# A change to a kernel

A Trainium2 kernel in raw Bass. Each change is traced through the code before it is run; then its result is given, and at the end why.

## The inputs

From the reference program:

~~~python
kernel_name = 'mk_adaln_d1_jaxref_r8_e789e4'
~~~

The reference program's inputs, by name, type and shape:

~~~text
L0_attn_hidden_states: float32 [8, 256, 256]
L0_attn_c_attn_w: float32 [256, 768]
L0_attn_c_attn_b: float32 [768]
L0_attn_c_proj_w: float32 [256, 256]
L0_attn_c_proj_b: float32 [256]
L0_attn_cam_gate: float32 [128]
L0_attn_cam_w0: float32 [1]
L0_attn_cam_w1: float32 [1]
L0_ffn_gate_weight: float32 [8, 256]
L0_ffn_gate_w: float32 [8, 176, 256]
L0_ffn_up_w: float32 [8, 176, 256]
L0_ffn_down_w: float32 [8, 256, 176]
L0_ffn_sh_gate_w: float32 [352, 256]
L0_ffn_sh_up_w: float32 [352, 256]
L0_ffn_sh_down_w: float32 [256, 352]
L0_c: float32 [8, 256]
L0_wmod: float32 [256, 1536]
~~~

## The kernel

This version passes the check below. Parts that the changes do not touch are left out, as marked.

~~~python
from contextlib import ExitStack
import numpy as np
import concourse.bass as bass
from concourse import mybir
ALU = mybir.AluOpType
ACT = mybir.ActivationFunctionType
F32 = mybir.dt.float32
F32R = mybir.dt.float32r
BF16 = mybir.dt.bfloat16
U32 = mybir.dt.uint32
I32 = mybir.dt.int32
AX = mybir.AxisListType
ds = bass.ds
P = 128
EPS = 1e-5
GUARD = 0.25
HEAD_DIM = 16
SCALE = float(HEAD_DIM) ** -0.5
LAYER_DEPTH = 0.5
META = 4
SKIP = 1 << 20
def adaln_block(nc, x_in, w_qkv, b_cols, w_proj, b_proj, gate_col, cam_w0, cam_w1,
                router_t, gu_t, down_t, sh_gu_t, sh_down_t, c_t, w_mod, out):
    B, S, D = x_in.shape
    NE = router_t.shape[1]
    F = down_t.shape[1]
    FS = sh_down_t.shape[0]
    KD = D // P
    TT = S // P
    T = B * S
    NPAIR = B // 2
    NT = (2 * T + NE * (P - 1)) // P
    REGION = T + P
    ROW = D + META
    FH = F // 2
    FT = [(f, min(P, FS - f)) for f in range(0, FS, P)]
    UNR = 3
    assert D == KD * P == 256 and S == TT * P == 256 and NT % UNR == 0 and F <= 256
    with ExitStack() as ctx:
        def sb(name, shape, dt=F32):
            return ctx.enter_context(nc.sbuf_tensor(name, shape, dt))
        def hilo(name, shape):
            return sb(name + "_hi", shape, F32R), sb(name + "_lo", shape, F32R)
        def sem(name):
            return ctx.enter_context(nc.semaphore(name))
# ... lines 46 to 100 left out
        s_h2_ready = sem("h2_ready")
        s_h2t_done = sem("h2t_done")
        s_h2_hi = sem("h2_hi")
        s_h2_lo = sem("h2_lo")
        s_lg_done = sem("lg_done")
        s_max2 = sem("max2")
        s_max1 = sem("max1")
# ... lines 108 to 131 left out
        s_h2_chain = sem("h2_chain")
        s_lg_copied = sem("lg_copied")
        s_rstd1 = sem("rstd1")
        s_rstd2 = sem("rstd2")
# ... lines 136 to 199 left out
        modrow = nc.dram_tensor("modrow", (B, 5 * D), F32, kind="Internal").ap()
        x1_dram = nc.dram_tensor("x1_dram", (B, S, D), F32, kind="Internal").ap()
        routed_in = nc.dram_tensor("routed_in", (NE * REGION, ROW), F32, kind="Internal").ap()
        routed_out = nc.dram_tensor("routed_out", (2 * T, D), F32, kind="Internal").ap()
        ident = sb("ident", [P, P])
        before = sb("before", [P, P], BF16)
# ... lines 206 to 213 left out
        lw = sb("lw", [P, 4])
        wrt = hilo("wrt", [P, KD, NE])
        wsgu = hilo("wsgu", [P, KD, 2 * FS])
        wsd = hilo("wsd", [P, len(FT), D])
        h2T = hilo("h2T", [P, KD, T])
        sacol = sb("sacol", [P, 2 * KD, B])
        h2all = sb("h2all", [P, B * TT, ROW])
        lgall = sb("lgall", [P, T])
        eps_t = sb("eps_t", [P, 2 * TT])
        minus_half = sb("minus_half", [P, 2 * TT])
# ... lines 224 to 227 left out
        def hilo_attention(name, shape):
            return tuple(attention_weights.enter_context(nc.sbuf_tensor(name + x, shape, F32R)) for x in ("_hi", "_lo"))
        wqkv = hilo_attention("wqkv", [P, KD, 3 * D])
        wproj = hilo_attention("wproj", [P, KD, D])
        psum = [ctx.enter_context(nc.psum_tensor(f"bank{i}", [P, 512], F32)) for i in range(8)]
        def parts(t, *idx):
            return t[0][idx], t[1][idx]
        def mm3(pe, out_ap, l, r, start, stop):
            pe.matmul(out_ap, l[1], r[0], start=start, stop=False)
            pe.matmul(out_ap, l[0], r[1], start=False, stop=False)
            return pe.matmul(out_ap, l[0], r[0], start=False, stop=stop)
        with ExitStack() as early:
            def tb(name, shape, dt=F32):
                return early.enter_context(nc.sbuf_tensor(name, shape, dt))
# ... lines 242 to 254 left out
            def staged(name):
                return stage[:, spans[name][0]:spans[name][1]]
            with nc.Block() as block:
# ... lines 258 to 298 left out
                def _(act):
# ... lines 300 to 312 left out
                    act.activation(wqkv[0][:, :, D:3 * D], q3[:, :, D:3 * D], ACT.Copy).then_inc(s_whi, 1)
                    for src, name, dst in ((s_wproj_in, "proj", wproj), (s_wrt_in, "rt", wrt), (s_wsgu_in, "sgu", wsgu)):
                        act.wait_ge(src, 16)
                        act.activation(dst[0][:], staged(name).rearrange("p (k n) -> p k n", k=KD),
# ... lines 317 to 322 left out
                def _(dve):
# ... lines 324 to 375 left out
                    dve.tensor_scalar(sacol[:, KD:2 * KD, :], mt[:, KD:2 * KD, :], 1.0, None, ALU.add).then_inc(s_sacol_ready, 1)
                    for n, (name, dst) in enumerate((("proj", wproj), ("rt", wrt), ("sgu", wsgu))):
                        dve.wait_ge(s_whi, 3 + n)
                        dve.tensor_tensor(dst[1][:], staged(name).rearrange("p (k n) -> p k n", k=KD),
# ... lines 380 to 405 left out
        with ExitStack() as attention:
            def tb(name, shape, dt=F32):
                return attention.enter_context(nc.sbuf_tensor(name, shape, dt))
            def two(name, shape, dt=F32):
                return [tb(f"{name}{u}", shape, dt) for u in range(2)]
            def two_hilo(name, shape):
                return [(tb(f"{name}{u}_hi", shape, F32R), tb(f"{name}{u}_lo", shape, F32R)) for u in range(2)]
# ... lines 413 to 417 left out
            QT = two_hilo("QT", [P, KD, S])
            KT = two_hilo("KT", [P, KD, S])
            VV = two_hilo("VV", [P, TT, D])
# ... lines 421 to 423 left out
            PT = two_hilo("PT", [P, KD, S])
# ... lines 425 to 436 left out
            rl = two("rl", [P, 2, TT])
            Sb, TR, CO, QK = psum[0:2], psum[2:4], psum[4:6], psum[6:8]
            def bank(t, a=2):
                return t[:, :].rearrange("p (a n) -> p a n", a=a)
            wq_ = lambda k, m: parts(wqkv, slice(None), k, slice(m * P, (m + 1) * P))
            def pe_xt(pe, b, u):
                pe.wait_ge(s_xn_ready, b + 1)
                for d in range(KD):
                    for t in range(TT):
                        last = pe.transpose(TR[u][:, d * S + t * P:d * S + (t + 1) * P],
                                            xa[u][:, t, d * P:(d + 1) * P], ident[:])
                last.then_inc(s_xt_done, 1)
            def pe_qk(pe, b, u):
                pe.wait_ge(s_h_lo, b + 1)
                if u == 1:
                    pe.wait_ge(s_qk_hi, b)
                    pe.wait_ge(s_qk_lo, b)
                for half, dst in enumerate(QK):
                    for m in range(KD):
                        for k in range(KD):
                            last = mm3(pe, dst[:, m * S:(m + 1) * S], wq_(k, half * KD + m),
                                       parts(hT[u], slice(None), k), k == 0, k == KD - 1)
                    last.then_inc(s_qk_done, 1)
            def pe_v(pe, b, u):
                for t in range(TT):
                    for k in range(KD):
                        last = mm3(pe, QK[u][:, t * D:(t + 1) * D],
                                   parts(hT[u], slice(None), k, slice(t * P, (t + 1) * P)),
                                   parts(wqkv, slice(None), k, slice(2 * D, 3 * D)), k == 0, k == KD - 1)
                last.then_inc(s_v_done, 1)
            def pe_scores(pe, b, u, second):
                if second:
                    pe.wait_ge(s_qp_hi, b + 1)
                    pe.wait_ge(s_qp_lo, b + 1)
                else:
                    pe.wait_ge(s_qk_hi, b + 1)
                    pe.wait_ge(s_qk_lo, b + 1)
                ks = KD if second else 1
                for t in range(TT):
                    for k in range(ks):
                        last = mm3(pe, Sb[u][:, t * S:(t + 1) * S],
                                   parts(QT[u], slice(None), k, slice(t * P, (t + 1) * P)),
                                   parts(KT[u], slice(None), k), k == 0, k == ks - 1)
                last.then_inc(s_s2_done if second else s_s1_done, 1)
            def pe_pt(pe, b, u, second):
                pe.wait_ge(s_exp2 if second else s_norm1, b + 1)
                for k in range(TT):
                    for t in range(TT):
                        last = pe.transpose(TR[u][:, k * S + t * P:k * S + (t + 1) * P],
                                            pr[u][:, t, k * P:(k + 1) * P], ident[:])
                last.then_inc(s_pt2_done if second else s_pt1_done, 1)
            def pe_ctx(pe, b, u, second):
                if second:
                    pe.wait_ge(s_pt2_hi, b + 1)
                    pe.wait_ge(s_pt2_lo, b + 1)
                else:
                    pe.wait_ge(s_pt1_hi, b + 1)
                    pe.wait_ge(s_pt1_lo, b + 1)
                    pe.wait_ge(s_v_hi, b + 1)
                    pe.wait_ge(s_v_lo, b + 1)
                for m in range(KD if second else 1):
                    for k in range(TT):
                        last = mm3(pe, CO[u][:, m * S:(m + 1) * S],
                                   parts(VV[u], slice(None), k, slice(m * P, (m + 1) * P)),
                                   parts(PT[u], slice(None), k), k == 0, k == TT - 1)
                last.then_inc(s_c2_done if second else s_c1_done, 1)
            def pe_out(pe, b, u):
                pe.wait_ge(s_ctx_hi, b + 1)
                pe.wait_ge(s_ctx_lo, b + 1)
                for t in range(TT):
                    for m in range(KD):
                        last = mm3(pe, CO[u][:, t * D:(t + 1) * D],
                                   parts(PT[u], slice(None), m, slice(t * P, (t + 1) * P)),
                                   parts(wproj, slice(None), m), m == 0, m == KD - 1)
                last.then_inc(s_o_done, 1)
            def pe_h2t(pe, b, u):
                pe.wait_ge(s_h2_ready, b + 1)
                for d in range(KD):
                    for t in range(TT):
                        last = pe.transpose(TR[u][:, d * S + t * P:d * S + (t + 1) * P],
                                            h2[u][:, t, d * P:(d + 1) * P], ident[:])
                last.then_inc(s_h2t_done, 1)
            def pe_logits(pe, b, u):
                pe.wait_ge(s_h2_hi, b + 1)
                pe.wait_ge(s_h2_lo, b + 1)
                for k in range(KD):
                    last = mm3(pe, Sb[u][0:NE, 0:S], parts(wrt, slice(None), k),
                               parts(h2T, slice(None), k, ds(b * S, S)), k == 0, k == KD - 1)
                last.then_inc(s_lg_done, 1)
            def act_exp(act, b, u, second):
                act.wait_ge(s_max2 if second else s_max1, b + 1)
                i = int(second)
                for t in range(TT):
                    last = act.activation(pr[u][:, t, :], Sb[u][:, t * S:(t + 1) * S], ACT.Exp,
                                          bias=nm[u][:, i, t:t + 1], accum_out=ls[u][:, i, t:t + 1])
                last.then_inc(s_exp2 if second else s_exp1, 1)
            def act_norm(act, b, u):
                act.wait_ge(s_rl1, b + 1)
                for t in range(TT):
                    last = act.activation(pr[u][:, t, :], pr[u][:, t, :], ACT.Copy, scale=rl[u][:, 0, t:t + 1])
                last.then_inc(s_norm1, 1)
            def act_copy(act, ready, b, dst, src, done):
                act.wait_ge(ready, b + 1)
                act.activation(dst, src, ACT.Copy).then_inc(done, 1)
            def act_h(act, b, u):
                act.wait_ge(s_xt_done, b + 1)
                for d in range(KD):
                    last = act.activation(ht[u][:, d, :], TR[u][:, d * S:(d + 1) * S], ACT.Identity,
                                          scale=sacol[:, KD + d, ds(b, 1)], bias=sacol[:, d, ds(b, 1)])
                last.then_inc(s_ht_ready, 1)
            def act_qk(act, b, u):
                for half, dst in enumerate((QT, KT)):
                    act.wait_ge(s_qk_done, 2 * b + 1 + half)
                    for m in range(KD):
                        last = act.activation(dst[u][0][:, m, :], QK[half][:, m * S:(m + 1) * S], ACT.Identity,
                                              bias=cols[:, half * KD + m:half * KD + m + 1])
                last.then_inc(s_qk_hi, 1)
            def act_tanh(act, b, u):
                act.wait_ge(s_c1_done, b + 1)
                act.activation(th[u][:], CO[u][:, 0:S], ACT.Tanh, scale=cols[:, 3 * KD:3 * KD + 1],
                               bias=cols[:, 3 * KD + 1:3 * KD + 2]).then_inc(s_tanh_done, 1)
            def act_ctx(act, b, u):
                act.wait_ge(s_c2_done, b + 1)
                act.activation(PT[u][0][:], bank(CO[u]), ACT.Copy).then_inc(s_ctx_hi, 1)
            def dve_max(dve, b, u, second):
                dve.wait_ge(s_s2_done if second else s_s1_done, b + 1)
                dve.tensor_reduce(nm[u][:, int(second), :], bank(Sb[u]), AX.X, ALU.max,
                                  negate=True).then_inc(s_max2 if second else s_max1, 1)
            def dve_rl(dve, b, u, second):
                i = int(second)
                dve.wait_ge(s_exp2 if second else s_exp1, b + 1)
                dve.reciprocal(rl[u][:, i, :], ls[u][:, i, :]).then_inc(s_rl2 if second else s_rl1, 1)
            def dve_lo(dve, ready, b, src, hi, lo, done):
                dve.wait_ge(ready, b + 1)
                dve.tensor_tensor(lo, src, hi.bitcast(F32), ALU.subtract).then_inc(done, 1)
            def dve_h(dve, b, u):
                dve.wait_ge(s_ht_ready, b + 1)
                dve.tensor_copy(hT[u][0][:], ht[u][:]).then_inc(s_h_hi, 1)
                dve.wait_ge(s_h_hi, b + 1)
                dve.tensor_tensor(hT[u][1][:], ht[u][:], hT[u][0][:].bitcast(F32), ALU.subtract).then_inc(s_h_lo, 1)
            def biased_lo(dve, dst, src, bias, m):
                return dve.scalar_tensor_tensor(dst[1][:, m, :], src[:, m * S:(m + 1) * S], bias,
                                                dst[0][:, m, :].bitcast(F32), ALU.add, ALU.subtract)
            def dve_qk(dve, b, u):
                dve.wait_ge(s_qk_hi, b + 1)
                for half, dst in enumerate((QT, KT)):
                    for m in range(KD):
                        last = biased_lo(dve, dst[u], QK[half], cols[:, half * KD + m:half * KD + m + 1], m)
                last.then_inc(s_qk_lo, 1)
            def dve_qp(dve, b, u):
                dve.wait_ge(s_tanh_done, b + 1)
                dve.wait_ge(s_qf_ready, b + 1)
                dve.scalar_tensor_tensor(qf[u][:], th[u][:], lw[:, 3:4], qf[u][:], ALU.mult, ALU.add).then_inc(s_qp_ready, 1)
            def dve_x1(dve, b, u):
                dve.wait_ge(s_o_done, b + 1)
                dve.wait_ge(s_rl2, b + 1)
                dve.wait_ge((s_mb0_in, s_mb1_in)[u], 8 * (b - u + 2))
                for t in range(TT):
                    last = dve.scalar_tensor_tensor(yb[u][:, t, :], CO[u][:, t * D:(t + 1) * D], rl[u][:, 1, t:t + 1],
                                                    mb[u][:, 0, :], ALU.mult, ALU.mult)
                last.then_inc(s_y_ready, 1)
            def dve_stats(dve, p, src, bst, mv, spare, stats, var, ready):
                for u in range(2):
                    dve.wait_ge(*ready(u))
                    for t in range(TT):
                        last = dve.bn_stats(bst[:, u * TT + t, :], src[u][:, t, :])
                last.then_inc(stats, 1)
                dve.wait_ge(stats, 2 * p + 1)
                dve.memset(spare[:], 0.0).then_inc(stats, 1)
                for j in range(2 * TT):
                    last = dve.bn_aggr(mv[:, j, :], bst[:, j, :])
                last.then_inc(var, 1)
            def dve_ln1_stats(dve, p):
                dve_stats(dve, p, xa, bst1, mv1, spare1, s_stats1, s_var1, lambda u: ((s_xa0_in, s_xa1_in)[u], 16 * (p + 1)))
            def dve_ln2_stats(dve, p):
                dve_stats(dve, p, xr, bst2, mv2, spare2, s_stats2, s_var2, lambda u: (s_x1_ready, 2 * p + 1 + u))
            def dve_normalise(dve, p, rstd, src, dst, mv, rs, done):
                dve.wait_ge(rstd, 2 * p + 2)
                for u in range(2):
                    for t in range(TT):
                        j = u * TT + t
                        last = dve.tensor_scalar(dst[u][:, t, :], src[u][:, t, :], mv[:, j, 0:1], rs[:, j:j + 1],
                                                 ALU.subtract, ALU.mult)
                    last.then_inc(done, 1)
            def pool_xg(pool, b, u):
                pool.wait_ge((s_xr0_in, s_xr1_in)[u], 8 * (b - u + 2))
                pool.wait_ge((s_mb0_in, s_mb1_in)[u], 8 * (b - u + 2))
                pool.tensor_tensor(xr[u][:], xr[u][:], mb[u][:, 1:2, :].to_broadcast([P, TT, D]), ALU.add).then_inc(s_xg_ready, 1)
            def pool_rstd(pool, p, var, mv, rs, rstd):
                pool.wait_ge(var, p + 1)
                pool.tensor_tensor(rs[:], mv[:, :, 1], eps_t[:], ALU.add).then_inc(rstd, 1)
                pool.wait_ge(rstd, 2 * p + 1)
                pool.tensor_tensor(rs[:], rs[:], minus_half[:], ALU.pow).then_inc(rstd, 1)
            def pool_qf(pool, b, u):
                pool.wait_ge(s_qk_lo, b + 1)
                pool.tensor_tensor(qf[u][:], QT[u][0][:, 0, :].bitcast(F32), QT[u][1][:, 0, :].bitcast(F32),
                                   ALU.add).then_inc(s_qf_ready, 1)
            def pool_x1(pool, b, u):
                pool.wait_ge(s_xg_ready, b + 1)
                pool.wait_ge(s_y_ready, b + 1)
                pool.tensor_tensor(xr[u][:], xr[u][:], yb[u][:], ALU.add).then_inc(s_x1_ready, 1)
            def pool_h2(pool, b, u):
                pool.wait_ge(s_xn2_ready, b + 1)
                if not (type(b) is int and b < 2):
                    pool.wait_ge((s_h2c0, s_h2c1)[u], 8 * (b - u))
                pool.tensor_tensor(h2[u][:], yb[u][:], mb[u][:, 2:3, :].to_broadcast([P, TT, D]), ALU.mult).then_inc(s_h2_chain, 1)
                pool.wait_ge(s_h2_chain, b + 1)
                pool.tensor_tensor(h2[u][:], h2[u][:], mb[u][:, 3:4, :].to_broadcast([P, TT, D]), ALU.add).then_inc(s_h2_ready, 1)
            def pair_of(p):
                return ((2 * p, 0), (2 * p + 1, 1))
            def pe_front(pe, p):
                for b, u in pair_of(p):
                    pe_xt(pe, b, u)
                for b, u in pair_of(p):
                    pe_qk(pe, b, u)
            def pe_turn(pe, p, post, front):
                for b, u in pair_of(p):
                    pe_scores(pe, b, u, False)
                for b, u in pair_of(p):
                    pe_v(pe, b, u)
                for b, u in pair_of(p):
                    pe_pt(pe, b, u, False)
                for b, u in pair_of(p):
                    pe_ctx(pe, b, u, False)
                if front:
                    for b, u in pair_of(p + 1):
                        pe_xt(pe, b, u)
                for b, u in pair_of(p):
                    pe_scores(pe, b, u, True)
                if front:
                    pe_qk(pe, 2 * p + 2, 0)
                for b, u in pair_of(p):
                    pe_pt(pe, b, u, True)
                for b, u in pair_of(p):
                    pe_ctx(pe, b, u, True)
                if front:
                    pe_qk(pe, 2 * p + 3, 1)
                if post:
                    for b, u in pair_of(p - 1):
                        pe_h2t(pe, b, u)
                pe_out(pe, 2 * p, 0)
                if post:
                    for b, u in pair_of(p - 1):
                        pe_logits(pe, b, u)
                pe_out(pe, 2 * p + 1, 1)
                if post:
                    pe.wait_ge(s_lg_copied, 2 * p)
            def act_turn(act, p, post, front):
                for b, u in pair_of(p):
                    act_exp(act, b, u, False)
                act_norm(act, 2 * p, 0)
                act_copy(act, s_v_done, 2 * p, VV[0][0][:], bank(QK[0]), s_v_hi)
                act_norm(act, 2 * p + 1, 1)
                act_copy(act, s_pt1_done, 2 * p, PT[0][0][:], bank(TR[0]), s_pt1_hi)
                act_copy(act, s_v_done, 2 * p + 1, VV[1][0][:], bank(QK[1]), s_v_hi)
                act_copy(act, s_pt1_done, 2 * p + 1, PT[1][0][:], bank(TR[1]), s_pt1_hi)
                for b, u in pair_of(p):
                    act_tanh(act, b, u)
                for b, u in pair_of(p):
                    act_copy(act, s_qp_ready, b, QT[u][0][:, 0, :], qf[u][:], s_qp_hi)
                if front:
                    for b, u in pair_of(p + 1):
                        act_h(act, b, u)
                for b, u in pair_of(p):
                    act_exp(act, b, u, True)
                for b, u in pair_of(p):
                    act_copy(act, s_pt2_done, b, PT[u][0][:], bank(TR[u]), s_pt2_hi)
                if front:
                    act_qk(act, 2 * p + 2, 0)
                for b, u in pair_of(p):
                    act_ctx(act, b, u)
                if front:
                    act_qk(act, 2 * p + 3, 1)
                if post:
                    act_post(act, p - 1)
            def act_post(act, p):
                for b, u in pair_of(p):
                    act_copy(act, s_h2t_done, b, h2T[0][:, :, ds(b * S, S)], bank(TR[u]), s_h2_hi)
                for b, u in pair_of(p):
                    act_copy(act, s_lg_done, b, lgall[0:NE, ds(b * S, S)], Sb[u][0:NE, 0:S], s_lg_copied)
            def dve_turn(dve, p, post, front):
                for b, u in pair_of(p):
                    dve_max(dve, b, u, False)
                if front:
                    dve_ln1_stats(dve, p + 1)
                for b, u in pair_of(p):
                    dve_rl(dve, b, u, False)
                for b, u in pair_of(p):
                    dve_lo(dve, s_v_hi, b, bank(QK[u]), VV[u][0][:], VV[u][1][:], s_v_lo)
                    dve_lo(dve, s_pt1_hi, b, bank(TR[u]), PT[u][0][:], PT[u][1][:], s_pt1_lo)
                if front:
                    dve_normalise(dve, p + 1, s_rstd1, xa, xa, mv1, rs1, s_xn_ready)
                for b, u in pair_of(p):
                    dve_qp(dve, b, u)
                for b, u in pair_of(p):
                    dve_lo(dve, s_qp_hi, b, qf[u][:], QT[u][0][:, 0, :], QT[u][1][:, 0, :], s_qp_lo)
                if front:
                    dve_h(dve, 2 * p + 2, 0)
                for b, u in pair_of(p):
                    dve_max(dve, b, u, True)
                if post:
                    dve_ln2_stats(dve, p - 1)
                if front:
                    dve_h(dve, 2 * p + 3, 1)
                for b, u in pair_of(p):
                    dve_rl(dve, b, u, True)
                for b, u in pair_of(p):
                    dve_lo(dve, s_pt2_hi, b, bank(TR[u]), PT[u][0][:], PT[u][1][:], s_pt2_lo)
                if post:
                    dve_normalise(dve, p - 1, s_rstd2, xr, yb, mv2, rs2, s_xn2_ready)
                if front:
                    dve_qk(dve, 2 * p + 2, 0)
                for b, u in pair_of(p):
                    dve_lo(dve, s_ctx_hi, b, bank(CO[u]), PT[u][0][:], PT[u][1][:], s_ctx_lo)
                if front:
                    dve_qk(dve, 2 * p + 3, 1)
                if post:
                    dve_h2_lo(dve, p - 1)
                for b, u in pair_of(p):
                    dve_x1(dve, b, u)
            def dve_h2_lo(dve, p):
                for b, u in pair_of(p):
                    dve_lo(dve, s_h2_hi, b, bank(TR[u]), h2T[0][:, :, ds(b * S, S)], h2T[1][:, :, ds(b * S, S)], s_h2_lo)
            def pool_turn(pool, p, post, front):
                if front:
                    pool_rstd(pool, p + 1, s_var1, mv1, rs1, s_rstd1)
                if post:
                    pool_rstd(pool, p - 1, s_var2, mv2, rs2, s_rstd2)
                    for b, u in pair_of(p - 1):
                        pool_h2(pool, b, u)
                if front:
                    pool_qf(pool, 2 * p + 2, 0)
                    pool_qf(pool, 2 * p + 3, 1)
                for b, u in pair_of(p):
                    pool_xg(pool, b, u)
                for b, u in pair_of(p):
                    pool_x1(pool, b, u)
            def sp_front(sp, p):
                for b, u in pair_of(p):
                    if not (type(p) is int and p == 0):
                        sp.wait_ge(s_xt_done, b - 1)
                    sp.dma_start(xa[u][:], x_in[ds(b, 1)].rearrange("o (t p) d -> p (o t) d", p=P)).then_inc((s_xa0_in, s_xa1_in)[u], 16)
            def sp_mid(sp, p, first):
                for b, u in pair_of(p):
                    if not first:
                        sp.wait_ge(s_h2_ready, b - 1)
                    sp.dma_start(mb[u][:], modrow[ds(b, 1), 0:4 * D].to_broadcast([P, 4 * D]).rearrange("p (j d) -> p j d", d=D)).then_inc((s_mb0_in, s_mb1_in)[u], 16)
                    if not first:
                        sp.wait_ge((s_x1_out0, s_x1_out1)[u], 8 * (b - u))
                    sp.dma_start(xr[u][:], x_in[ds(b, 1)].rearrange("o (t p) d -> p (o t) d", p=P)).then_inc((s_xr0_in, s_xr1_in)[u], 16)
            def sp_store(sp, p):
                for b, u in pair_of(p):
                    sp.wait_ge(s_x1_ready, b + 1)
                    sp.dma_start(x1_dram[ds(b, 1)].rearrange("o (t p) d -> p (o t) d", p=P), xr[u][:]).then_inc((s_x1_out0, s_x1_out1)[u], 16)
            def sp_keep(sp, p):
                for b, u in pair_of(p):
                    sp.wait_ge(s_h2_ready, b + 1)
                    sp.dma_start(h2all[:, ds(b * TT, TT), 0:D], h2[u][:]).then_inc((s_h2c0, s_h2c1)[u], 16)
            with nc.Block() as block:
                @block.sync
                def _(sp):
                    sp_front(sp, 0)
                    sp_front(sp, 1)
                    sp_mid(sp, 0, True)
                    with sp.Fori(1, NPAIR - 1) as p:
                        sp_front(sp, p + 1)
                        sp_store(sp, p - 1)
                        sp_mid(sp, p, False)
                        sp_keep(sp, p - 1)
                    p = NPAIR - 1
                    sp_store(sp, p - 1)
                    sp_mid(sp, p, False)
                    sp_keep(sp, p - 1)
                    sp_store(sp, p)
                    sp_keep(sp, p)
                    for x in (s_x1_out0, s_x1_out1, s_h2c0, s_h2c1):
                        sp.wait_ge(x, 16 * NPAIR)
                @block.gpsimd
                def _(pool):
                    pool_rstd(pool, 0, s_var1, mv1, rs1, s_rstd1)
                    for b, u in pair_of(0):
                        pool_qf(pool, b, u)
                    pool_turn(pool, 0, False, True)
                    with pool.Fori(1, NPAIR - 1) as p:
                        pool_turn(pool, p, True, True)
                    p = NPAIR - 1
                    pool_turn(pool, p, True, False)
                    pool_rstd(pool, p, s_var2, mv2, rs2, s_rstd2)
                    for b, u in pair_of(p):
                        pool_h2(pool, b, u)
                @block.scalar
                def _(act):
                    for b, u in pair_of(0):
                        act_h(act, b, u)
                    for b, u in pair_of(0):
                        act_qk(act, b, u)
                    act_turn(act, 0, False, True)
                    with act.Fori(1, NPAIR - 1) as p:
                        act_turn(act, p, True, True)
                    act_turn(act, NPAIR - 1, True, False)
                    act_post(act, NPAIR - 1)
                @block.vector
                def _(dve):
                    dve_ln1_stats(dve, 0)
                    dve_normalise(dve, 0, s_rstd1, xa, xa, mv1, rs1, s_xn_ready)
                    for b, u in pair_of(0):
                        dve_h(dve, b, u)
                    for b, u in pair_of(0):
                        dve_qk(dve, b, u)
                    dve_turn(dve, 0, False, True)
                    with dve.Fori(1, NPAIR - 1) as p:
                        dve_turn(dve, p, True, True)
                    dve_turn(dve, NPAIR - 1, True, False)
                    p = NPAIR - 1
                    dve_ln2_stats(dve, p)
                    dve_normalise(dve, p, s_rstd2, xr, yb, mv2, rs2, s_xn2_ready)
                    dve_h2_lo(dve, p)
                @block.tensor
                def _(pe):
                    pe_front(pe, 0)
                    pe_turn(pe, 0, False, True)
                    with pe.Fori(1, NPAIR - 1) as p:
                        pe_turn(pe, p, True, True)
                    pe_turn(pe, NPAIR - 1, True, False)
                    p = NPAIR - 1
                    for b, u in pair_of(p):
                        pe_h2t(pe, b, u)
                    for b, u in pair_of(p):
                        pe_logits(pe, b, u)
        attention_weights.close()
        with ExitStack() as ffn:
            def tb(name, shape, dt=F32):
                return ffn.enter_context(nc.sbuf_tensor(name, shape, dt))
            def ring(name, n, shape, dt=F32):
                return [tb(f"{name}{r}", shape, dt) for r in range(n)]
            def ring_hilo(name, n, shape):
                return [(tb(f"{name}{r}_hi", shape, F32R), tb(f"{name}{r}_lo", shape, F32R)) for r in range(n)]
            W1 = KD * 2 * F
            wgu = (tb("wgu_hi", [P, KD, NE * 2 * F], F32R), tb("wgu_lo", [P, KD, NE * 2 * F], F32R))
            wdn = (tb("wdn_hi", [FH, 2, NE * D], F32R), tb("wdn_lo", [FH, 2, NE * D], F32R))
            wstage = ring("wstage", 2, [P, W1 + 2 * D])
            res = tb("res", [P, B, TT, D])
            gball = lgall[:].rearrange("p (b o d) -> p b o d", b=B, o=1)
            x1b = ring("x1b", 2, [P, TT, D])
            sact = ring("sact", 2, [P, S])
            aact = ring("aact", 2, [P, S])
            aT = ring_hilo("aT", 2, [P, len(FT), S])
            og = ring("og", 2, [P, TT, D])
            xt_in = ring("xt_in", 4, [P, ROW])
            eT = [tuple(h[:, 0, q * S:(q + 1) * S].rearrange("p (k n) -> p k n", k=KD) for h in h2T) for q in range(4)]
            avT = [tuple(h[0:FH, 1, q * S:(q + 1) * S].rearrange("p (k n) -> p k n", k=2) for h in h2T) for q in range(2)]
            sg = [wstage[q][:, 0:F] for q in range(2)]
            av = [wstage[q][:, F:2 * F] for q in range(2)]
            yo = [wstage[q % 2][:, 2 * F + q // 2 * D:2 * F + (q // 2 + 1) * D] for q in range(4)]
            second = ring("second", 2, [P, 1])
            wt = ring("wt", 2, [P, 1])
            dest = ring("dest", 4, [P, 1], U32)
            NR = T // P
            NG = NE // 2
            taken = [0]
            def scratch(*shape):
                n = int(np.prod(shape))
                at = B // 2 * TT * D + taken[0]
                taken[0] += n
                flat = res[:].rearrange("p b t d -> p (b t d)")[:, at:at + n]
                names = "abc"[:len(shape)]
                return flat.rearrange(f"p ({' '.join(names)}) -> p {' '.join(names)}", **dict(zip(names, shape)))
            r_sc = scratch(NR, NE)
            r_mx = scratch(NR)
            r_gm = scratch(NR, NG)
            r_gt, r_eq = (lgall[:, i * NR * NE * NE:(i + 1) * NR * NE * NE].rearrange("p (t j i) -> p t j i", j=NE, i=NE)
                          for i in range(2))
            r_grank = scratch(NR, NG)
            r_rank = scratch(NR, NE)
            r_sel = scratch(2, NR, NE)
            r_both = scratch(NR, NE // 2).bitcast(BF16)
            r_pos = scratch(NR, NE)
            r_tmp = scratch(2, NR, NE)
            r_slot = scratch(2, NR)
            slot_u = tb("slot_u", [P, 2, NR], U32)
            r_w = scratch(2, NR)
            r_at = scratch(2, NR)
            r_cnt = scratch(NE)
            r_last = scratch(NE)
            r_end = scratch(NE, T // P)
# ... lines 922 to 926 left out
            def gu_stage(r):
                return wstage[r][:, 0:W1].rearrange("p (k n) -> p k n", k=KD)
            def dn_stage(r):
                return wstage[r][0:FH, W1:].rearrange("p (j n) -> p j n", j=2)
            def bank2(t, n=256):
                return t[:, 0:2 * n].rearrange("p (a n) -> p a n", a=2)
            GUb = [psum[0:3], psum[3:6]]
            DN = psum[6:8]
            XTb, EGU, ATb, EDN = psum[0:2], psum[2:4], psum[4:6], psum[6:8]
            LOG = psum[6][:, 0:NR * NE]
            RNK = psum[7][:, 0:NR * NE]
            TOT = psum[7][:, NR * NE:(NR + 1) * NE]
            def pe_logits_t(pe):
                for j in range(NR):
                    last = pe.transpose(LOG[:, j * NE:(j + 1) * NE], lgall[0:NE, j * P:(j + 1) * P], ident[0:NE, 0:NE])
                last.then_inc(s_lt_done, 1)
            def pe_rank(pe):
                pe.wait_ge(s_both_ready, 1)
                pe.matmul(RNK, before[:], r_both.rearrange("p t e -> p (t e)"), start=True, stop=False)
                for j in range(NR - 1):
                    pe.matmul(RNK[:, (j + 1) * NE:].rearrange("p (t e) -> p t e", e=NE), ones[:],
                              r_both[:, j:j + 1, :].to_broadcast([P, NR - 1 - j, NE]), start=False, stop=(j == NR - 2))
                for j in range(NR):
                    last = pe.matmul(TOT, ones[:], r_both[:, j, :], start=(j == 0), stop=(j == NR - 1))
                last.then_inc(s_rank_done, 1)
            def dve_route_scores(dve):
                dve.wait_ge(s_lt_done, 1)
                L = LOG.rearrange("p (t e) -> p t e", e=NE)
                dve.tensor_reduce(r_mx, L, AX.X, ALU.max).then_inc(s_rt_a, 1)
                dve.wait_ge(s_rt_a, 1)
                dve.tensor_tensor(r_sc, L, r_mx.unsqueeze(2).to_broadcast([P, NR, NE]), ALU.subtract).then_inc(s_rt_a, 1)
            def act_route(act):
                act.wait_ge(s_rt_a, 2)
                act.activation(r_sc, r_sc, ACT.Exp).then_inc(s_rt_exp, 1)
            def dve_route_select(dve):
                k = [0]
                def done(ins):
                    ins.then_inc(s_rt_b, 1)
                    k[0] += 1
                    return k[0]
# ... lines 967 to 1015 left out
                def done(ins):
                    ins.then_inc(s_rt_c, 1)
                    k[0] += 1
                    return k[0]
# ... lines 1020 to 1037 left out
                def done(ins):
                    ins.then_inc(s_tab, 1)
                    k[0] += 1
                    return k[0]
# ... lines 1042 to 1078 left out
            def pool_scatter(pool):
                pool.wait_ge(s_slots_ready, 1)
                for j in range(NR):
                    for i in range(2):
                        pool.indirect_dma_start(
                            out=routed_in, out_offset=bass.IndirectOffsetOnAxis(slot_u[:, i, j:j + 1], 0),
                            in_=h2all[:, j, :], in_offset=None).then_inc(s_scattered, 16)
            def sp_weights(sp, e, r):
                if 2 <= e < 2 + NEP:
                    sp.wait_ge(s_split_pool, e - 1)
                elif e >= 2 + NEP:
                    sp.wait_ge(s_split_dve, e - 1 - NEP)
                sp.dma_start(gu_stage(r), gu_t[:, ds(e, 1), :].rearrange("(k p) o n -> p k (o n)", p=P)).then_inc((s_est0_in, s_est1_in)[r], 16)
                sp.dma_start(dn_stage(r), down_t[ds(e, 1)].rearrange("o (j p) n -> p (o j) n", p=FH)).then_inc((s_est0_in, s_est1_in)[r], 16)
            def act_weights(act, e, r):
                act.wait_ge((s_est0_in, s_est1_in)[r], 16 * (e - r) + 32)
                act.activation(wgu[0][:, :, ds(e * (2 * F), 2 * F)], gu_stage(r), ACT.Copy)
                act.activation(wdn[0][:, :, ds(e * D, D)], dn_stage(r), ACT.Copy).then_inc(s_ew_hi, 1)
            NEP = 3
            def lo_gu(eng, e, r):
                eng.wait_ge(s_ew_hi, e + 1)
                return eng.tensor_tensor(wgu[1][:, :, ds(e * (2 * F), 2 * F)], gu_stage(r),
                                         wgu[0][:, :, ds(e * (2 * F), 2 * F)].bitcast(F32), ALU.subtract)
            def lo_dn(eng, e, r):
                return eng.tensor_tensor(wdn[1][:, :, ds(e * D, D)], dn_stage(r),
                                         wdn[0][:, :, ds(e * D, D)].bitcast(F32), ALU.subtract)
            def pool_weights(pool, e, r):
                lo_gu(pool, e, r)
                lo_dn(pool, e, r).then_inc(s_split_pool, 1)
            def sp_shared(sp, b, u, first):
                if not first:
                    sp.wait_ge(s_res_ready, b - 1)
                sp.dma_start(x1b[u][:], x1_dram[ds(b, 1)].rearrange("o (t p) d -> p (o t) d", p=P)).then_inc((s_x1b0_in, s_x1b1_in)[u], 16)
            def pe_shared_up(pe, b, u, first):
                if not first:
                    pe.wait_ge(s_act_mul, len(FT) * (b - 1))
                for j, (f, m) in enumerate(FT):
                    for g in range(2):
                        for k in range(KD):
                            last = mm3(pe, GUb[u][j][0:m, g * S:(g + 1) * S],
                                       parts(wsgu, slice(None), k, slice(g * FS + f, g * FS + f + m)),
                                       parts(h2T, slice(None), k, ds(b * S, S)), k == 0, k == KD - 1)
                    last.then_inc(s_shgu_done, 1)
            def SJ(u, j):
                return (u * len(FT) + j) % 2
            def act_shared(act, b, u):
                def hi(j):
                    f, m = FT[j]
                    act.wait_ge(s_act_mul, b * len(FT) + j + 1)
                    act.activation(aT[u][0][0:m, j, :], aact[SJ(u, j)][0:m, :], ACT.Copy).then_inc(s_a_hi, 1)
# ... lines 1129 to 1138 left out
                def lo(j):
                    f, m = FT[j]
                    dve.wait_ge(s_a_hi, b * len(FT) + j + 1)
                    dve.tensor_tensor(aT[u][1][0:m, j, :], aact[SJ(u, j)][0:m, :], aT[u][0][0:m, j, :].bitcast(F32),
                                      ALU.subtract).then_inc(s_a_lo, 1)
# ... lines 1144 to 1161 left out
            def pe_shared_down(pe, b, u, first):
                if not first:
                    pe.wait_ge(s_og_ready, b - 1)
                pe.wait_ge(s_a_lo, len(FT) * (b + 1))
                for t in range(TT):
                    for j, (f, m) in enumerate(FT):
                        last = mm3(pe, DN[u][:, t * D:(t + 1) * D],
                                   parts(aT[u], slice(0, m), j, slice(t * P, (t + 1) * P)),
                                   parts(wsd, slice(0, m), j), j == 0, j == len(FT) - 1)
                last.then_inc(s_shdn_done, 1)
            def dve_shared_scale(dve, b, u):
                dve.wait_ge(s_shdn_done, b + 1)
                dve.wait_ge(s_gb_in, 16)
                dve.wait_ge((s_x1b0_in, s_x1b1_in)[u], 8 * (b - u + 2))
                dve.tensor_tensor(og[u][:], bank2(DN[u]), gball[:, ds(b, 1)].rearrange("p b o d -> p (b o) d").to_broadcast([P, TT, D]),
                                  ALU.mult).then_inc(s_og_ready, 1)
            def dve_shared_add(dve, b, u):
                dve.wait_ge(s_og_ready, b + 1)
                dve.tensor_tensor(res[:, ds(b, 1)].rearrange("p o t d -> p (o t) d"), og[u][:], x1b[u][:], ALU.add).then_inc(s_res_ready, 1)
            def sp_tile(sp, t, r, first):
                sp.wait_ge(s_table_ready, 1)
                row = sp.value_load(tile_u[0:1, 1, ds(t, 1)], min_val=0, max_val=NE * REGION - P)
                if not first:
                    sp.wait_ge(s_pad_out, 16 * NE)
                    sp.wait_ge(s_ea_ready, t - 3)
                sp.dma_start(xt_in[r][:], routed_in[ds(row, P), :]).then_inc(tile_sems[r], 16)
            tile_sems = [s_tile0_in, s_tile1_in, s_tile2_in, s_tile3_in]
            out_sems = [s_tile0_out, s_tile1_out, s_tile2_out, s_tile3_out]
            def tile_wait(t, r):
                return 4 * (t - r) + 16
            def pe_tile_in(pe, t, r):
                pe.wait_ge(tile_sems[r], tile_wait(t, r))
                for d in range(KD):
                    last = pe.transpose(XTb[r % 2][:, d * P:(d + 1) * P], xt_in[r][:, d * P:(d + 1) * P], ident[:])
                last.then_inc(s_ext_done, 1)
            def pe_expert(pe, experts, t, r):
                pe.wait_ge(s_table_ready, 1)
                pe.reg_load(experts[r], tile_u[0:1, 0, ds(t, 1)])
            def expert_of(pe, experts, r):
                return pe.snap(experts[r], min_val=0, max_val=NE - 1)
            def pe_tile_up(pe, experts, t, r):
                e = expert_of(pe, experts, r)
                pe.wait_ge(s_ex_lo, t + 1)
                for k in range(KD):
                    last = mm3(pe, EGU[r % 2][:, 0:2 * F], parts(eT[r], slice(None), k),
                               parts(wgu, slice(None), k, ds(e * (2 * F), 2 * F)), k == 0, k == KD - 1)
                last.then_inc(s_egu_done, 1)
            def pe_tile_act(pe, t, r):
                pe.wait_ge(s_ea_ready, t + 1)
                for j in range(2):
                    last = pe.transpose(ATb[r % 2][0:FH, j * P:(j + 1) * P], av[r % 2][:, j * FH:(j + 1) * FH], ident[:])
                last.then_inc(s_eat_done, 1)
            def pe_tile_down(pe, experts, t, r):
                e = expert_of(pe, experts, r)
                pe.wait_ge(s_ea_lo, t + 1)
                for j in range(2):
                    last = mm3(pe, EDN[r % 2][:, 0:D], parts(avT[r % 2], slice(None), j),
                               parts(wdn, slice(None), j, ds(e * D, D)), j == 0, j == 1)
                last.then_inc(s_edn_done, 1)
            def act_tile_in(act, t, r):
                act.wait_ge(s_ext_done, t + 1)
                act.activation(eT[r][0], bank2(XTb[r % 2], P), ACT.Copy).then_inc(s_ex_hi, 1)
            def act_tile_silu(act, t, r):
                act.wait_ge(s_egu_done, t + 1)
                act.activation(sg[r % 2], EGU[r % 2][:, 0:F], ACT.Silu).then_inc(s_esilu, 1)
            def act_tile_act(act, t, r):
                act.wait_ge(s_eat_done, t + 1)
                act.activation(avT[r % 2][0], bank2(ATb[r % 2], P)[0:FH], ACT.Copy).then_inc(s_ea_hi, 1)
            def act_tile_out(act, t, r, first):
                act.wait_ge(s_edn_done, t + 1)
                if not first:
                    act.wait_ge(out_sems[r], 4 * (t - r))
                act.activation(yo[r], EDN[r % 2][:, 0:D], ACT.Copy).then_inc(s_ey_ready, 1)
            def dve_tile_in(dve, t, r):
                dve.wait_ge(s_ex_hi, t + 1)
                dve.tensor_tensor(eT[r][1], bank2(XTb[r % 2], P), eT[r][0].bitcast(F32), ALU.subtract).then_inc(s_ex_lo, 1)
            def dve_tile_meta(dve, t, r):
                q = r % 2
                dve.wait_ge(tile_sems[r], tile_wait(t, r))
                if not (type(t) is int and t < 4):
                    dve.wait_ge(out_sems[r], 4 * (t - r))
                dve.tensor_tensor(second[q][:], xt_in[r][:, D + 2:D + 3], eid_f[:, ds(t, 1)], ALU.not_equal).then_inc(s_esecond, 1)
                dve.wait_ge(s_esecond, t + 1)
                dve.scalar_tensor_tensor(wt[q][:], xt_in[r][:, D + 1:D + 2], second[q][:, 0:1], xt_in[r][:, D:D + 1],
                                         ALU.mult, ALU.add)
                dve.scalar_tensor_tensor(dest[r][:], second[q][:], float(T), xt_in[r][:, D + 3:D + 4],
                                         ALU.mult, ALU.add).then_inc(s_emeta, 1)
            def dve_tile_act(dve, t, r):
                q = r % 2
                dve.wait_ge(s_emeta, t + 1)
                dve.wait_ge(s_esilu, t + 1)
                dve.scalar_tensor_tensor(av[q], sg[q], wt[q][:, 0:1], EGU[q][:, F:2 * F],
                                         ALU.mult, ALU.mult).then_inc(s_ea_ready, 1)
            def dve_tile_lo(dve, t, r):
                q = r % 2
                dve.wait_ge(s_ea_hi, t + 1)
                dve.tensor_tensor(avT[q][1], bank2(ATb[q], P)[0:FH], avT[q][0].bitcast(F32), ALU.subtract).then_inc(s_ea_lo, 1)
            def pool_tile(pool, t, r):
                pool.wait_ge(s_emeta, t + 1)
                pool.wait_ge(s_ey_ready, t + 1)
                pool.indirect_dma_start(out=routed_out, out_offset=bass.IndirectOffsetOnAxis(dest[r][:, 0:1], 0),
                                        in_=yo[r], in_offset=None,
                                        bounds_check=2 * T - 1, oob_is_err=False).then_inc(out_sems[r], 16)
            def steps(eng, one):
                for t in range(4):
                    one(t, t, t >= 1, True, True)
                with eng.Fori(1, (NT - 3) // 4) as i:
                    for v in range(4):
                        one(4 * i + v, v, True, True, True)
                for t in range(NT - 3, NT):
                    one(t, t % 4, True, t < NT - 1, False)
            LASTT = NT - 1
# ... lines 1274 to 1276 left out
            def on_pool(b):
                return b % 4 == 3
            def fin_count(b, step):
                return 3 * sum(on_pool(c) == on_pool(b) for c in range(b)) + step
            def final(eng, b, fin):
                eng.wait_ge(y_sems[b], 32)
                eng.tensor_tensor(y_all[0][:, b], y_all[0][:, b], y_all[1][:, b], ALU.add).then_inc(fin, 1)
                eng.wait_ge(fin, fin_count(b, 1))
                eng.tensor_tensor(y_all[0][:, b], y_all[0][:, b], gball[:, b].to_broadcast([P, TT, D]), ALU.mult).then_inc(fin, 1)
                eng.wait_ge(fin, fin_count(b, 2))
                eng.tensor_tensor(res[:, b], res[:, b], y_all[0][:, b], ALU.add).then_inc(fin, 1)
            with nc.Block() as block:
                @block.sync
                def _(sp):
# ... lines 1291 to 1295 left out
                    def padding(e):
                        sp.wait_ge(s_pad_written, 2)
                        sp.wait_ge(s_pad_ready, 1)
                        row = sp.value_load(pad_u[0:1, e:e + 1], min_val=0, max_val=NE * REGION - P)
                        sp.dma_start(routed_in[ds(row, P), :], pad[:]).then_inc(s_pad_out, 16)
                    for b in range(2, B):
                        sp_weights(sp, b, b % 2)
# ... lines 1303 to 1325 left out
                def _(pool):
                    pool.memset(pad[:], 0.0).then_inc(s_pad_written, 1)
                    pool.wait_ge(s_pad_written, 1)
                    pool.memset(pad[:, D + META - 1:D + META], float(SKIP)).then_inc(s_pad_written, 1)
                    for e in range(NEP):
                        pool_weights(pool, e, e % 2)
                    pool_scatter(pool)
                    for t in range(NT):
                        pool_tile(pool, t, t % 4)
                    for b in range(B):
                        if on_pool(b):
                            final(pool, b, s_fin_pool)
# ... lines 1338 to 1347 left out
                    def one(t, r, back, up, ahead):
                        if up:
                            act_tile_silu(act, t + 1, (r + 1) % 4)
                        if ahead:
                            act_tile_in(act, t + 3, (r + 3) % 4)
                        act_tile_act(act, t, r)
                        if back:
                            act_tile_out(act, t - 1, (r - 1) % 4, type(t) is int and t < 5)
# ... lines 1356 to 1374 left out
                    def one(t, r, back, up, ahead):
                        if up:
                            dve_tile_meta(dve, t + 1, (r + 1) % 4)
                            dve_tile_act(dve, t + 1, (r + 1) % 4)
                        if ahead:
                            dve_tile_in(dve, t + 3, (r + 3) % 4)
                        dve_tile_lo(dve, t, r)
# ... lines 1382 to 1408 left out
                    def one(t, r, back, up, ahead):
                        if up:
                            pe_tile_up(pe, experts, t + 1, (r + 1) % 4)
                        if not (type(t) is int and t >= NT - 2):
                            pe_expert(pe, experts, t + 2, (r + 2) % 4)
                        if ahead:
                            pe_tile_in(pe, t + 3, (r + 3) % 4)
                        pe_tile_act(pe, t, r)
                        if back:
                            pe_tile_down(pe, experts, t - 1, (r - 1) % 4)
# ... lines 1419 to 1429 left out
def kernel(L0_attn_hidden_states, L0_attn_c_attn_w, L0_attn_c_attn_b, L0_attn_c_proj_w, L0_attn_c_proj_b,
# ... lines 1431 to 1434 left out
    def lay(a):
        return np.ascontiguousarray(a)
# ... lines 1437 to 1455 left out
    args = [nc.dram_tensor(n, a.shape, mybir.dt.from_np(a.dtype), kind="ExternalInput").ap() for n, a in arrays.items()]
    out = nc.dram_tensor("out", arrays["x"].shape, F32, kind="ExternalOutput").ap()
# ... lines 1458 to 1461 left out
~~~

## The check

Each version is built for the chip and then run in the instruction-level simulator with its race detector on. The run must end, and the outputs must be finite and agree with the reference within bounds. A version can fail by a data race, a semaphore race, a deadlock, NaN or inf, wrong values, a read of memory that it has not written, or a refusal by the build. The simulator fills memory that was never written with NaN and refuses most reads of bytes that still belong to an earlier tile. The race detector takes semaphore waits and drains, with what follows from them, as order. Queue order serves between TensorE's matmuls and transposes, except in the row-tile case below; on another engine it does not order a compute instruction's write after an earlier compute instruction's read, whatever the distance. It also counts as data races, when nothing orders them, two engines on one PSUM bank and 32-partition quadrant, reads included; two matmuls from different row tiles of one tiling mode into one bank and quadrant; and two Pool instructions in which different Q7 cores both read or both write the same 16 partitions, the cores being counted from each operand's start partition. A wait on an engine's compute instruction covers its earlier compute instructions. Most reads of SBUF or PSUM bytes last written under another tensor's name are refused, padding included.

## Change 1, to the kernel above

~~~diff
--- before.py
+++ after.py
@@ -520,7 +520,7 @@
                 pe.wait_ge(s_h2_hi, b + 1)
                 pe.wait_ge(s_h2_lo, b + 1)
                 for k in range(KD):
-                    last = mm3(pe, Sb[u][0:NE, 0:S], parts(wrt, slice(None), k),
+                    last = mm3(pe, TR[u][0:NE, 0:S], parts(wrt, slice(None), k),
                                parts(h2T, slice(None), k, ds(b * S, S)), k == 0, k == KD - 1)
                 last.then_inc(s_lg_done, 1)
             def act_exp(act, b, u, second):
@@ -654,6 +654,8 @@
                     pe_scores(pe, b, u, False)
                 for b, u in pair_of(p):
                     pe_v(pe, b, u)
+                if post:
+                    pe.wait_ge(s_lg_copied, 2 * p - 2)
                 for b, u in pair_of(p):
                     pe_pt(pe, b, u, False)
                 for b, u in pair_of(p):
@@ -671,16 +673,14 @@
                     pe_ctx(pe, b, u, True)
                 if front:
                     pe_qk(pe, 2 * p + 3, 1)
+                pe_out(pe, 2 * p, 0)
                 if post:
                     for b, u in pair_of(p - 1):
                         pe_h2t(pe, b, u)
-                pe_out(pe, 2 * p, 0)
+                pe_out(pe, 2 * p + 1, 1)
                 if post:
                     for b, u in pair_of(p - 1):
                         pe_logits(pe, b, u)
-                pe_out(pe, 2 * p + 1, 1)
-                if post:
-                    pe.wait_ge(s_lg_copied, 2 * p)
             def act_turn(act, p, post, front):
                 for b, u in pair_of(p):
                     act_exp(act, b, u, False)
@@ -713,7 +713,7 @@
                 for b, u in pair_of(p):
                     act_copy(act, s_h2t_done, b, h2T[0][:, :, ds(b * S, S)], bank(TR[u]), s_h2_hi)
                 for b, u in pair_of(p):
-                    act_copy(act, s_lg_done, b, lgall[0:NE, ds(b * S, S)], Sb[u][0:NE, 0:S], s_lg_copied)
+                    act_copy(act, s_lg_done, b, lgall[0:NE, ds(b * S, S)], TR[u][0:NE, 0:S], s_lg_copied)
             def dve_turn(dve, p, post, front):
                 for b, u in pair_of(p):
                     dve_max(dve, b, u, False)
@@ -742,10 +742,10 @@
                     dve_rl(dve, b, u, True)
                 for b, u in pair_of(p):
                     dve_lo(dve, s_pt2_hi, b, bank(TR[u]), PT[u][0][:], PT[u][1][:], s_pt2_lo)
+                if front:
+                    dve_qk(dve, 2 * p + 2, 0)
                 if post:
                     dve_normalise(dve, p - 1, s_rstd2, xr, yb, mv2, rs2, s_xn2_ready)
-                if front:
-                    dve_qk(dve, 2 * p + 2, 0)
                 for b, u in pair_of(p):
                     dve_lo(dve, s_ctx_hi, b, bank(CO[u]), PT[u][0][:], PT[u][1][:], s_ctx_lo)
                 if front:
~~~

### Trace

1. The hunks in order.
 - `pe_logits`: output moves from `Sb[u]` (psum 0/1) to `TR[u]` (psum 2/3), [NE, S] fp32 at columns 0..255.
 - `pe_turn`: adds `pe.wait_ge(s_lg_copied, 2 * p - 2)` before the first `pe_pt`, under `post`.
 - `pe_turn` tail: order becomes out(2p), h2t pair, out(2p+1), logits pair; the closing `pe.wait_ge(s_lg_copied, 2 * p)` goes.
 - `act_post`: logits copy reads `TR[u]`, increments `s_lg_copied`.
 - `dve_turn`: `dve_qk(2p+2)` moves ahead of `dve_normalise(p-1)`.

2. Operand legality. A matmul into PSUM of 256 fp32 columns fits one 2 KiB bank, and ScalarE may read it. `start` on k == 0 clears the bits of that bank's written quadrants. The previous contents of `TR[u]` are finished transposes, so no open sum is lost. The shapes of writer and copy agree.

3. Do logits(p-1) overwrite the h2 transposes too early? The readers of those are the ACT copy (`s_h2_hi`) and `dve_h2_lo` (`s_h2_lo`). `pe_logits` waits for both at b + 1 before its first matmul. Closed for each u by those two waits.

4. Does h2t(p-1) overwrite pt2 of turn p? `pe_ctx(..., True)` waited `s_pt2_hi` and `s_pt2_lo` for both batches earlier on the PE queue. Closed.

5. The new wait, by numbers. Each act_post adds 2 to `s_lg_copied`. Turn 1 waits 0, with no logits yet issued. Turn 2 waits 2, the copies of pair 0, whose logits PE issues in turn 1. Turn p waits 2p-2, which is pairs 0..p-2, exactly the logits left in TR at the end of turn p-1. The first TR write in turn p is `pe_pt`, after the wait; scores write Sb and `pe_v` writes QK. Steady turns are covered, the last one (p = NPAIR-1) included: it waits 2·NPAIR-4, pairs 0..NPAIR-3.

6. Deadlock through the new orders? out(2p) needs `s_ctx_hi` from act_ctx and `s_ctx_lo` from DVE, neither behind h2t. h2t needs `s_h2_ready`: Pool after `dve_normalise`, now behind `dve_qk(2p+2)`, which needs act_qk, fed by a `pe_qk` issued before pt2. out(2p+1) needs only ctx values. DVE then does `dve_h2_lo`, fed by h2t and ACT. `dve_x1` needs o_done for both outs, which PE issues before logits. No cycle.

7. Other uses of the lost wait inside the loop. scores1(p+1) writes `Sb[u]`; its last readers are dve_max and act_exp of the second scores, covered by `s_exp2` in `pe_pt`. Sb has no logits reader any more. The yb write in `dve_x1` after Pool's read in `pool_h2` still follows `dve_h2_lo`, through h2_hi, h2t_done and h2_ready. CO written by ctx1(p+1) after `dve_x1` is covered by `s_pt1_lo`, which DVE raises later.

8. The moved `dve_qk` writes QT[0]/KT[0] low parts; it waits `s_qk_hi`, and act_qk waited `s_qk_done`, issued by PE after scores2(p). Harmless.

9. The epilogue, which has no `pe_turn` after it. In `pe_turn(NPAIR-1)` logits(NPAIR-2) go to TR[0], TR[1]; ACT copies them at the end of its turn. PE then runs `pe_h2t(pe, b, u)` for pair NPAIR-1, transposing into `TR[u]` at columns 0..511. Its only wait is `s_h2_ready, b + 1`. Does that imply the ACT logits copies are done?

10. The chain backwards: `pool_h2` ← `s_xn2_ready` ← `dve_normalise` ← Pool rstd and `dve_ln2_stats` ← `s_x1_ready` ← `s_y_ready` ← `dve_x1`. The latest ACT increment that DVE took is `s_h2_hi` in `dve_h2_lo(NPAIR-2)`. In `act_post` both `s_h2_hi` copies come before both logits copies. The SP side adds only h2c and mb semaphores. `s_lg_copied` at 2·NPAIR-2 is waited by nobody before this h2t; the old closing wait did it. So ACT's read of `TR[u][0:NE, 0:S]` and PE's transposes into it have no order, and share bank and quadrant. In time the copy likely ends first, but the detector takes only waits and drains, with what follows from them, and none stands here.

11. Left-out lines do not touch this: both blocks' bodies here are printed.

12. Forecast: steady turns are closed by the new wait. The epilogue's h2t over the pair NPAIR-2 logits in TR is unordered on every schedule, so a data race on PSUM is expected, with no earlier hang or refusal found.

Verdict before the run: it fails with a data race (chance of passing: 5 in 100).

### Result

The version failed with a data race.

~~~text
PsumBankConflict: PSUM bank conflict (core 0): PE WRITE(bank2) and the earlier Activation READ(bank2) both use PSUM bank 2, partitions 0-31, and nothing orders them: the earlier instruction is Activation instruction #170 and engine PE is only synchronized with Activation instructions through #169.
Prior Instruction I-794 : ACT Activation wait:S[lg_done]>=5 out=[dt.float32@lgall_set+1024:[[2048, 8], [1, 256]]] in=[dt.float32@bank2_set:[[512, 8], [1, 256]], 0, 1, 0] func=ActivationFunctionType.Copy  update:S[lg_copied]++1
Current Instruction I-1988 :  PE Matmult wait:S[h2_ready]>=7 out=[dt.float32@bank2_set:[[512, 128], [1, 128]]] in=[dt.float32@ident_set:[[128, 128], [1, 128]], dt.float32@h20_set:[[512, 128], [1, 128]]] start_tensor_calc=True stop_tensor_calc=True is_transpose=True tile_size=(128, 128) tile_position=(0, 0) 
~~~

## Trying a fix

Step 10 found this. The message's bank2 is `TR[0]`; `lg_done>=5` is the logits copy of b=4, `h2_ready>=7` the epilogue `pe_h2t` of b=6. PE is ordered only through #169; the copy is #170. PE needs `s_lg_copied` at `2 * NPAIR - 2` there.

~~~diff
--- before.py
+++ after.py
@@ -859,4 +859,5 @@
                         pe_turn(pe, p, True, True)
                     pe_turn(pe, NPAIR - 1, True, False)
+                    pe.wait_ge(s_lg_copied, 2 * NPAIR - 2)
                     p = NPAIR - 1
                     for b, u in pair_of(p):
~~~

The wait counts every copy of pairs 0 to NPAIR-2, both banks included, before either epilogue transpose. Pair NPAIR-1's copies depend on later PE logits, so the count is not disturbed. ACT reaches the counted copies through logits already issued, hence no deadlock. The remaining risk is a race hidden by the first one, such as a use of the removed closing wait in code that was left out. Chance of passing: 93 in 100.

The patched version passed the check.

The run confirms that the wait closes the race and that no further fault shows in the check; the patched version was not run on a chip. The patch cures the fault and keeps every hunk of the change. It orders a little more than the race asks for: the transposes into `TR[0]` also wait for the copy out of `TR[1]`. The run tested no hunk alone.

## Why change 1 failed

The rule comes from the message and the page "PSUM — Partial Sum Buffer" of the Trainium skill: two engines on one bank and quadrant need an order. In the passing kernel the logits sat in `Sb`, apart from these transposes, and the closing wait of the last turn stood before them as well.

That page says the chip does not arbitrate, and a collision gives an error and wrong data. The run does not show whether the two accesses would overlap in time on a chip.

The trace in hindsight. The forecast was right. Steps 9 and 10 decided it.

Step 10 has a false aside: "The SP side adds only h2c and mb semaphores". The chain also takes `s_xr0_in` and `s_xr1_in`, through `pool_xg`, `s_xg_ready` and `pool_x1`; SP's waits ahead of those loads are on `s_x1_out0` and `s_x1_out1` and, earlier in its queue, on `s_h2_ready`, `s_x1_ready` and `s_xt_done`; none brings `s_lg_copied` at 2·NPAIR-2, so the finding stands.

Step 11 says "both blocks' bodies here are printed". The attention block's five engine bodies are complete; the early and the FFN blocks have lines left out.

Steps 5 and 12 credit the steady turns to the new wait. The wait on `s_norm1` in the first `pe_pt` would order them too: ACT raises it in turn p, after the copies of pair p-2 in its queue.

The passing run supports the steady-turn closings of steps 3 to 8: the patched version keeps the in-loop wait and the change's order of outs and transposes.

To carry over. When a wait is moved from the end of a loop turn to the next turn's start, list the code after the last turn that uses the buffer it guards. That code needs the wait for the last turn's readers itself, unless another wait or a drain, or what follows from them, already orders it after them.
